# A change to a kernel

A Trainium2 kernel in raw Bass. Each change is traced through the code before it is run; then its result is given, and at the end why.

## The inputs

The reference program's inputs, by name, type and shape:

~~~text
x: float32 [2, 1024, 256]
ctx_1024: float32 [2, 77, 256]
mask_Bx1xSxS2_bk1: bool [2, 1, 1024, 77]
mask_Bx1xSxS2_ik1: int32 [2, 1, 1024, 77]
mask_BxSxS2_ik1: int32 [2, 1024, 77]
mask_BxS2_bf1: bool [2, 77]
L0_xattn_Wq: float32 [256, 256]
L0_xattn_bq: float32 [256]
L0_xattn_Wk: float32 [256, 256]
L0_xattn_bk: float32 [256]
L0_xattn_Wv: float32 [256, 256]
L0_xattn_bv: float32 [256]
L0_xattn_Wo: float32 [256, 256]
L0_xattn_bo: float32 [256]
L0_ffn_gate_w: float32 [8, 256]
L0_ffn_gate_b: float32 [8]
L0_ffn_expert_w: float32 [8, 256, 256]
L0_ffn_expert_b: float32 [8, 256]
L1_xattn_wq: float32 [256, 256]
L1_xattn_wk: float32 [256, 256]
L1_xattn_wv: float32 [256, 256]
L1_xattn_wo: float32 [256, 256]
L1_xattn_bo: float32 [256]
L1_ffn_rhs: float32 [256, 256]
L2_xattn_gamma: float32 [256]
L2_xattn_beta: float32 [256]
L2_ffn_gate_weight: float32 [8, 256]
L2_ffn_e_score_correction_bias: float32 [8]
L2_ffn_gate_proj: float32 [8, 128, 256]
L2_ffn_up_proj: float32 [8, 128, 256]
L2_ffn_down_proj: float32 [8, 256, 128]
L3_xattn_Wq: float32 [256, 1024]
L3_xattn_Wk: float32 [256, 256]
L3_xattn_Wv: float32 [256, 256]
L3_xattn_Wo: float32 [1024, 256]
L3_xattn_rel_pos_bias: float32 [16, 768]
L3_ffn_router_w: float32 [256, 8]
L3_ffn_router_b: float32 [8]
L3_ffn_w1: float32 [8, 256, 1024]
L3_ffn_b1: float32 [8, 1024]
L3_ffn_w2: float32 [8, 1024, 256]
L3_ffn_b2: float32 [8, 256]
L3_ffn_ow1: float32 [256, 1024]
L3_ffn_ob1: float32 [1024]
L3_ffn_ow2: float32 [1024, 256]
L3_ffn_ob2: float32 [256]
~~~

## The kernel

This version passes the check below. Parts that the changes do not touch are left out, as marked.

~~~python
import numpy as np
import concourse.bass as bass
from concourse import mybir
from contextlib import ExitStack
F32 = mybir.dt.float32
F32R = mybir.dt.float32r
BF16 = mybir.dt.bfloat16
I32 = mybir.dt.int32
U8 = mybir.dt.uint8
ALU = mybir.AluOpType
ACT = mybir.ActivationFunctionType
AX = mybir.AxisListType
P = 128
NT = 16
TB = 8
D = 256
CL = 77
HC = 8 * CL
QC = 4 * CL
NEG = -float(2 ** 50)
MAGIC = 12582912.0
NJ = 23
CAP = 320
OVER = 2048 - CAP
NS3 = 8 * CAP + OVER
NE3 = 8
# ... lines 27 to 40 left out
class Token:
    __slots__ = ("sem", "v", "t")
    def __init__(self):
        self.sem, self.v, self.t = None, None, None
class Past:
    def __init__(self, tok):
        self.tok = tok
    @property
    def v(self):
        return self.tok.v
    t = 0.0
class Steps:
# ... lines 53 to 58 stand in the diff
class Clock:
    W = 4096 / 1.2
# ... lines 61 to 66 left out
    def run(self, t, cost, act):
        while cost > 0:
            self.at(t)
            left = max((self.k + 1) * self.W - t, 0.01)
            rate = 1.0 if self.fast else 2.0
            part = min(left, cost * rate)
            self.busy += part * act / cost
            act -= act * (part / rate) / cost
            cost -= part / rate
            t += part
            if cost < 1e-6:
                break
        return t
class Lane:
    def __init__(self, sem, box):
        self.sem, self.n, self.prog, self.seen, self.box = sem, 0, [], {}, box
        self.t, self.clock = 0.0, None
    def wait(self, *toks):
        for k in toks:
            if k is None:
                continue
            if isinstance(k, list):
# ... lines 89 to 97 stand in the diff
    def own(self):
        self.n += 1
        return self.sem, self.n, 1
# ... lines 101 to 130 stand in the diff
    def get(self):
        while not self.q:
            yield
        return self.q.pop(0)
    def free(self, i, *toks):
        self.q.append((i, list(toks)))
    def after(self, *toks):
# ... lines 138 to 146 stand in the diff
            return ctx.enter_context(nc.sbuf_tensor("s_" + name, shape, dt))
        def under(name, cols, skip=0, dt=F32R):
# ... lines 149 to 151 left out
        def sem(name):
            return ctx.enter_context(nc.semaphore("q_" + name))
        box = Steps()
        PE, AC, DV, PO, SP = (Lane(sem(n), box) for n in ("pe", "act", "dve", "pool", "sp"))
        PE.clock = Clock()
        ps = ctx.enter_context(nc.psum_tensor("ps", [P, 8, 512], F32))
        X = sb("X", [P, NT, D])
        XN = sb("XN", [P, NT, D])
        XNT = sb("XNT", [P, 2, 2, 512])
        KS0 = under("KS0", 2464)
        KQ = sb("KQ", [P, 2464])
        PB = sb("PB", [P, 3, 640])
# ... lines 164 to 193 left out
        VAUG = sb("VAUG", [P, 2, 16, 17])
        LG = sb("LG", [P, 2, 8, 8])
        RT = sb("RT", [P, 2, 12, 64])
        RV = sb("RV", [P, 2, 24, 8])
        SLOT = sb("SLOT", [P, 2, 2, 8], I32)
        EIDF = sb("EIDF", [P, 2, 24])
        EID = sb("EID", [P, 2, 24], I32)
        CNT3 = sb("CNT3", [1, 20], I32)
        BASE = sb("BASE", [P, 5, 9])
        FULL = sb("FULL", [P, 3, 8])
        EIDE = sb("EIDE", [1, NE3], I32)
        B1E = sb("B1E", [P, 2, 8])
        MB3 = sb("MB3", [P, 4, 45], BF16)
        IDX = sb("IDX", [P, 8, 16], I32)
        ST = sb("ST", [P, 4, 24])
# ... lines 209 to 220 left out
        OB = sb("OB", [P, P], BF16)
        MB = sb("MB", [P, 2, 84], BF16)
        RSQ = sb("RSQ", [P, 2, 256], BF16)
# ... lines 224 to 237 left out
        T = {}
        counts = {}
        dsem = {}
        def arrives(key):
            if key not in dsem:
                dsem[key] = sem("d_" + key)
            def counter():
                counts[key] = counts.get(key, 0) + 16
                return dsem[key], counts[key], 16
            return counter
        def dma(lane, key, o, i, cost=480.0):
            n = 4
            for st, c in o.ap:
                n *= c
            return lane.put(cost, lambda e: e.dma_start(o, i), arrives(key), lambda t: box.moved(t, n))
# ... lines 253 to 257 left out
        def need(*key):
            key = key if len(key) > 1 else key[0]
            while key not in T:
                yield
            return T[key]
        def needs(keys):
            out_ = []
# ... lines 265 to 330 left out
        rXS, rXST, rYB, rHB, rHT = Ring(2), Ring(2), Ring(3), Ring(2), Ring(2)
        def bank(g, cols=512, parts=P, off=0):
            return ps[0:parts, 4 + g, off:off + cols]
        def mm(o, l, r, start, stop, n, dt="f", mark=False, tp=None):
            array = {"f": 4, "r": 1, "b": 1}[dt] * n / 2.4
            cost = max(array, {"f": 214.0, "r": 107.0, "b": 30.0}[dt]), array
            f = lambda e: e.matmul(o, l, r, start=start, stop=stop)
            if mark:
                return PE.do(cost, f, late=230.0)
            PE.quiet(cost, f)
        def tr(o, i, parts=P, mark=False):
            f = lambda e: e.transpose(o, i, IDN[0:parts, 0:parts])
            if mark:
                return PE.do((107.0, 107.0), f, late=230.0)
            PE.quiet((107.0, 107.0), f)
        def act(o, i, fn, n, **kw):
            return AC.do(50 + n / 1.2 + 45 * len(kw), lambda e: e.activation(o, i, fn, **kw))
        def tt(o, a, b_, op, n):
            return DV.do(65 + n / 0.96, lambda e: e.tensor_tensor(o, a, b_, op=op))
        def ts(o, a, s1, s2, op0, op1, n):
            cost = 65 + n / 0.96 + (0 if isinstance(s1, float) else 62)
            return DV.do(cost, lambda e: e.tensor_scalar(o, a, s1, s2, op0=op0, op1=op1)) if op1 is not None else \
                DV.do(cost, lambda e: e.tensor_scalar(o, a, s1, None, op0=op0))
        def stt(o, a, s, b_, op0, op1, n):
            return DV.do(65 + n / 0.96 + (0 if isinstance(s, float) else 62), lambda e: e.scalar_tensor_tensor(o, a, s, b_, op0=op0, op1=op1))
        def red(o, a, op, n, negate=False):
            return DV.do(65 + n / 0.96, lambda e: e.tensor_reduce(o, a, axis=AX.X, op=op, negate=negate))
        def vcopy(o, a, n):
            return DV.do(65 + n / 0.96, lambda e: e.tensor_copy(o, a))
        def recip(o, a, n):
            return DV.do(65 + 6.4 * n, lambda e: e.reciprocal(o, a))
        def pts(o, a, s1, s2, op0, op1, n):
            return PO.do(200 + n / 1.2, lambda e: e.tensor_scalar(o, a, s1, s2, op0=op0, op1=op1))
        def ptt(o, a, b_, op, n):
            return PO.do(150 + 2.5 * n / 1.2, lambda e: e.tensor_tensor(o, a, b_, op=op))
        ZSRC = XST[:, :, :, :].rearrange("p a b c -> p (a b c)")
        ONF = HB[0:33, 0, 0, :]
        def consts():
            fills = [(ONF, 1.0), (VAUG[0:CL, :, :, 16:17], 1.0), (PB[:, :, HC:640], 0.0), (OB[:, :], 1.0), (ZROW, 0.0),
                     (CN[0:CL, :, D:D + 1], 1.0), (MB[:, :, :], 0.0), (MB3[:, :, :], 0.0), (BASE[:, 0, 0:8], 0.0), (BASE[:, 0, 8:9], float(8 * CAP)), (BR[:, :].bitcast(F32), 0.0)]
            for k, (o, v) in enumerate(fills):
                f = PO.do(1400 if k == 10 else 200, lambda e, o=o, v=v: e.memset(o, v))
                PO.wait(f)
# ... lines 374 to 391 left out
        def zeros():
            for b in range(2):
                old = []
                for t in range(8 * b, 8 * b + 8):
                    old += yield from need("p0", t)
                for r in (rGA, rXS, rXST, rYB, rHB, rHT):
                    r.after(old)
                PO.wait(old)
            z = PO.do(400, lambda e: e.memset(ZSRC[:, 0:D], 0.0))
            SP.wait(z)
            for k in range(2):
                T["zero", k] = dma(SP, f"z{k}", xs_d[k].rearrange("(p r) d -> p (r d)", p=P), bc(ZSRC[:, 0:1], [[0, NJ], [1, D]]))
            none = ZSRC[:, D:D + P].bitcast(I32)
            z = PO.do(300, lambda e: e.memset(none, NOROW))
            SP.wait(z)
            whole = NR3 // P * P
            dma(SP, "z2", tok3_d[0:whole, :].rearrange("(p r) d -> p (r d)", p=P), bc(none[:, 0:1], [[0, NR3 // P], [1, P]]))
            T["zero", 2] = dma(SP, "z2", tok3_d[whole:, :], none[0:NR3 - whole, :])
            rXST.after(T["zero", 0], T["zero", 1], T["zero", 2])
            yield
        def ln4(src, toks, dst, wfree):
# ... lines 413 to 446 left out
            AC.wait(wfree, k)
# ... lines 448 to 465 left out
        def xn_turn(b, c, k):
# ... lines 467 to 469 left out
            for i in range(2):
# ... lines 471 to 475 left out
                AC.wait(fr, p)
# ... lines 477 to 483 left out
        def kv01(l, b):
# ... lines 485 to 498 left out
            rest, held = PB[:, e, 0:QC], PB[:, e, QC:HC].bitcast(F32R)
            if l == 0:
# ... lines 501 to 503 left out
                AC.wait(a)
# ... lines 505 to 507 left out
            else:
                AC.wait(p, ef)
# ... lines 510 to 526 left out
            AC.wait(p, T.get(("va", b)), T["fill"])
# ... lines 528 to 546 left out
        def lnq01(l, b, c):
# ... lines 548 to 553 left out
            for h in range(2):
# ... lines 555 to 558 left out
                AC.wait(p, fr)
                for j in range(2):
                    own = slice(64 * j, 64 * j + 64)
                    o, i = QS[q][own, 2 * h + j, :], ps[own, 4 + g, :]
                    if l == 0:
                        AC.wait(T["vec"])
# ... lines 565 to 569 left out
                for j in range(2):
                    own, other = slice(64 * j, 64 * j + 64), slice(64 - 64 * j, 128 - 64 * j)
# ... lines 572 to 581 left out
        def softmax(sl, mask):
# ... lines 583 to 593 left out
            AC.wait(a)
# ... lines 595 to 597 left out
        def turn(e, tok):
            u, uf = yield from rPT.get()
            g, gf = yield from gen.get()
            PE.wait(gf, tok)
            for j in range(4):
                p = tr(bank(g, 128, off=128 * j), PB[:, e, 128 * j:128 * j + 128], mark=j == 3)
            AC.wait(uf, p)
# ... lines 605 to 611 left out
            AC.wait(uf, p)
# ... lines 613 to 617 left out
        def att01(l, t, h):
# ... lines 619 to 632 left out
            sl, sf = yield from sco.get()
# ... lines 634 to 642 left out
            e, tok = yield from softmax(sl, p)
# ... lines 644 to 664 left out
        def tail01(l, t):
# ... lines 666 to 674 left out
            AC.wait(p, uf)
# ... lines 676 to 692 left out
        def first_max(v, oh, tmp, m, n, idx, tok, g=8):
            DV.wait(tok)
# ... lines 695 to 714 left out
        def logits(b, c, layer, wi, bias):
            k = yield from xn_chunk(b, c, layer)
            s, done, pt = yield from xn_turn(b, c, k)
            g, gf = yield from gen.get()
            PE.wait(gf, done, T["cst2"])
            for i in range(4):
                for k in range(2):
                    p = mm(bank(g, 8, off=8 * i), XNT[:, s, k, 128 * i:128 * i + 128], GW[:, wi, k, :], k == 0, k == 1, 8, mark=i + k == 4)
            rXNT.free(s, p)
            xfree[b, c] = pt
            DV.wait(p, T.get(("lgfree", b)), T["cst2"])
            o = LG[:, b, 4 * c:4 * c + 4, :]
            src = bank(g, 32).rearrange("p (t e) -> p t e", e=8)
            if bias is None:
                a = vcopy(o, src, 32)
            else:
                a = tt(o, src, bc(GB[:, bias:bias + 1], [[0, 4], [1, 8]]), ALU.add, 32)
            gen.free(g, a)
            T["lg", layer, b, c] = a
            yield
        def all_logits(b, layer):
            return [(yield from need("lg", layer, b, 0)), (yield from need("lg", layer, b, 1))]
        def dispatch(b, layer, oh1, oh2, tok):
            DV.wait(tok, T.get(("mbfree", b)), T["fill2"])
# ... lines 739 to 761 left out
            first = RV[:, b, 9, :]
# ... lines 763 to 780 left out
            sl = vcopy(SLOT[:, b, :, :], sf, 16)
            t3 = XST_E(b)
            a = tt(t3, bc(end[0:1, :], [[0, NJ], [1, 8]]), cst(C_END, [[8, NJ], [1, 8]], 1), ALU.is_le, NJ * 8)
            DV.wait(a)
            yield
            a = red(EIDF[0:1, b, 0:NJ], t3, ALU.add, NJ * 8)
            DV.wait(a, T.get(("eidfree", b)))
            yield
            T["eid", layer, b] = ts(EID[0:1, b, 0:NJ], EIDF[0:1, b, 0:NJ], 7.0, None, ALU.min, None, NJ)
            yield
            PO.wait(sl, T["zero", b], T.get(("xsfree", b)), T["xn", layer, b, 0], T["xn", layer, b, 1])
            sc = []
            for t in range(8):
                for k in range(2):
                    sc = scatter(f"sc{b}", xs_d[b], XN[:, 8 * b + t, :], SLOT[:, b, k, t:t + 1])
                yield
            T["xs", layer, b] = sc
# ... lines 798 to 806 left out
        def weights0():
            raw = R2[:, 0:4096]
            d = dma(SP, "ew", raw.rearrange("p (k n) -> p k n", k=2), I["ew"].rearrange("(k p) n -> p k n", p=P))
            T["eb"] = dma(SP, "eb", EB, I["eb"])
            yield
            for b in range(2):
                AC.wait((yield from need("bvuse", b)))
            AC.wait(d, (yield from need("br", 0)), (yield from need("mk", 0)), (yield from need("ub")), (yield from need("ones")))
            for k in range(2):
                for j in range(4):
                    part = slice(2048 * k + 512 * j, 2048 * k + 512 * j + 512)
                    a = act(EWH[k][j], raw[:, part], ACT.Copy, 512)
                    yield
                    DV.wait(a)
                    a = tt(EWL[:, part], raw[:, part], EWH[k][j].bitcast(F32), ALU.subtract, 512)
                    yield
            DV.wait(T["cst2"])
            h = vcopy(GWR[:, :, 0:8], GW[:, 0], 16)
            DV.wait(h)
            T["ew"] = [a, tt(GWR[:, :, 8:16], GW[:, 0], GWR[:, :, 0:8].bitcast(F32), ALU.subtract, 16)]
            yield
        def gates0(b, c):
# ... lines 829 to 833 left out
            for i in range(2):
# ... lines 835 to 839 left out
                AC.wait(fr, p)
# ... lines 841 to 853 left out
            for i in range(4):
                own = slice(128 * i, 128 * i + 128)
# ... lines 856 to 875 left out
            AC.wait(d)
# ... lines 877 to 894 left out
        def prod0(t):
# ... lines 896 to 903 left out
            AC.wait(p, uf)
# ... lines 905 to 915 left out
            own = slice(128 * i, 128 * i + 128)
# ... lines 917 to 938 left out
        def route2(b):
# ... lines 940 to 942 left out
            AC.wait(lg)
# ... lines 944 to 994 left out
        regs = {}
        def expert(layer, b, j):
# ... lines 997 to 1006 left out
            PE.wait(eid, [Past(k) for k in rf])
# ... lines 1008 to 1012 left out
            AC.wait(p, uf)
# ... lines 1014 to 1028 left out
            AC.wait(p, hf)
# ... lines 1030 to 1042 left out
            AC.wait(p, tf)
# ... lines 1044 to 1054 left out
            if j % 2:
                AC.wait(p, yf)
# ... lines 1057 to 1073 left out
        def combine(layer, b, t):
# ... lines 1075 to 1080 left out
            PO.wait(sf, ys)
# ... lines 1082 to 1097 left out
        def rhs_quant():
# ... lines 1099 to 1116 left out
            for k in range(2):
# ... lines 1118 to 1121 left out
                AC.wait(p)
# ... lines 1123 to 1134 left out
            AC.wait(p)
# ... lines 1136 to 1142 left out
        def quant(b, c):
# ... lines 1144 to 1167 left out
            for i in range(4):
# ... lines 1169 to 1174 left out
                AC.wait(p, uf)
# ... lines 1176 to 1195 left out
        def att2(b, c):
# ... lines 1197 to 1213 left out
            AC.wait(a, ef)
# ... lines 1215 to 1225 left out
            AC.wait(p, uf)
# ... lines 1227 to 1231 left out
            for i in range(4):
                g, gf = yield from gen.get()
                PE.wait(gf, a, T["fill2"], T["cst2"])
# ... lines 1235 to 1243 left out
            for i in range(4):
                PO.wait(T["xn", 4, b, c], T["cst2"])
# ... lines 1246 to 1262 left out
        def prep3():
# ... lines 1264 to 1286 left out
            for b in range(2):
# ... lines 1288 to 1313 left out
                AC.wait(p, z1)
# ... lines 1315 to 1340 left out
                for h in range(2):
                    for j in range(5):
# ... lines 1343 to 1347 left out
                        AC.wait(p, used)
# ... lines 1349 to 1359 left out
        def ln3(b, c):
            k = yield from xn_chunk(b, c, 6)
            s, done, pt = yield from xn_turn(b, c, k)
            xfree[b, c] = pt
            T["q3", b, c] = (s, done)
            T["q3use", b, c] = []
        def att3(t, h):
# ... lines 1367 to 1373 left out
            if h == 0:
                rb, rf = yield from rRB.get()
                SP.wait(rf, T["prep3"])
# ... lines 1377 to 1397 left out
            PO.wait(a)
# ... lines 1399 to 1405 left out
            AC.wait(p, wf)
# ... lines 1407 to 1409 left out
            sl, sf = yield from sco.get()
# ... lines 1411 to 1433 left out
            AC.wait(a, rf)
# ... lines 1435 to 1442 left out
            PO.wait(a)
# ... lines 1444 to 1448 left out
            PE.wait(gf, toks, T["vwo", b])
            for j in range(5):
                p = mm(bank(g, D), PT[:, u, 128 * j:128 * j + 128], VWO[:, b, h, j, :], j == 0, j == 4, D, mark=j == 4)
            rPT.free(u, p)
            T["vwouse", t, h] = p
            yield
            if h == 1:
                yield from need("x65", t)
            DV.wait(p, T.get(("x65", t)))
            a = tt(X[:, t, :], X[:, t, :], bank(g, D), ALU.add, D)
# ... lines 1459 to 1464 left out
        def keep3(b, c):
            t0 = 8 * b + 4 * c
            rows = x7_d[P * t0:P * t0 + 512, :].rearrange("(t p) d -> p t d", p=P)
            k = yield from need("xn", 7, b, c)
            xs = []
            for t in range(t0, t0 + 4):
                xs.append((yield from need("x", 7, t)))
            SP.wait(xs)
            dma(SP, f"x7{b}", rows[:, :, D:2 * D], X[:, t0:t0 + 4, :])
            SP.wait(k)
            T["x7", b, c] = dma(SP, f"x7{b}", rows[:, :, 0:D], XN[:, t0:t0 + 4, :])
            yield
        def prefix(out_, mask, n, tok):
            PE.wait(tok, T["ub"], T["fill2"])
# ... lines 1479 to 1483 left out
        def route3(b, c):
            k = 2 * b + c
            lg = yield from need("lg", 7, b, c)
            own = slice(32 * c, 32 * c + 32)
# ... lines 1488 to 1527 left out
            if k == 1:
                full, first, more = (FULL[:, j, :] for j in range(3))
# ... lines 1530 to 1554 left out
                x = ts(full, full, 128.0, None, ALU.mult, None, 8)
                y = ts(more, first, 128.0, float(NS3), ALU.mult, ALU.add, 8)
                DV.wait(x, y)
                yield
                x = tt(first, cst(C_E320, [[1, 8]]), full, ALU.subtract, 8)
                DV.wait(x)
                yield
                x = tt(more, more, first, ALU.subtract, 8)
                DV.wait(x)
                yield
            n = 8 if b == 0 else 4
            own, t0 = (slice(0, 64), 0) if b == 0 else (own, 4 * c)
            rn = lambda j: RV[:, b, j, t0:t0 + n]
            oh = RT[:, b, 0, own].rearrange("p (t e) -> p t e", e=8)
            for j in range(3 if b == 0 else 2):
                x = tt(RT[:, b, 3 + j, own].rearrange("p (t e) -> p t e", e=8), oh, bc(FULL[:, j, 0:1], [[0, n], [1, 8]]), ALU.mult, 8 * n)
# ... lines 1571 to 1589 left out
            DV.wait(x, T.get(("slotfree", b)))
            yield
            x = tt(SLOT[:, b, 0, t0:t0 + n], rn(4), rn(7 if b == 0 else 6), ALU.add, n)
            if k == 3:
                DV.wait(e)
                v = ts(FULL[:, 1, :], BASE[:, 4, 0:8], float(CAP), None, ALU.min, None, 8)
                DV.wait(v)
                tt(CNT3[0:1, 8:16], FULL[0:1, 1, :], FULL[0:1, 0, :], ALU.subtract, 8)
                T["cnt3", 1] = ts(CNT3[0:1, 16:17], BASE[0:1, 4, 8:9], -float(8 * CAP), None, ALU.add, None, 1)
            yield
            PO.wait(x, T["zero", 2], T["cst2"])
            for t in range(t0, t0 + n):
                sc = scatter(f"sc{b}", tok3_d, CST[:, C_TOK + 8 * b + t:C_TOK + 8 * b + t + P].bitcast(I32), SLOT[:, b, 0, t:t + 1])
                yield
            if c == 1:
                T["slots3", b] = sc
            T["xn7use", b, c] = a
        XS3 = [ATT[:, :, :].rearrange("p a d -> p (a d)"), OT[:, :, :, :].rearrange("p a k n -> p (a k n)")] + [KQ[:, 512 * k:512 * k + 512] for k in range(4)]
        CNF = CN[:, :, :].rearrange("p b d -> p (b d)")
        XT3 = [v.rearrange("p (k n) -> p k n", k=2) for v in [CNF[:, 256 * k:256 * k + 256] for k in range(2)] + [XNT[:, a, k, 256 * j:256 * j + 256] for a in range(2) for k in range(2) for j in range(2)]]
        HT3 = [r[:, o:o + 1024].rearrange("p (m n) -> p m n", m=8) for r, o in ((R2, 4096), (R2, 5120), (R3, 0), (R3, 1024), (R4, 0), (R4, 1024))]
        FW = [R2[:, 0:4096], FWB[:, :], R1[:, 0:4096], R1[:, 4096:8192], XN[:, :, :].rearrange("p t d -> p (t d)")]
        rXS3, rXT3, rHT3, wide, rB2, rIDX = Ring(2), Ring(2), Ring(2), Ring(4), Ring(2), Ring(8)
        def chunks_of(x, early):
            if early:
                return [(x, P * x, NS3 + P * x, P, True)]
            n = CAP if x < 8 else OVER
            return [(x, c, CAP * x + c, min(P, n - c), False) for c in range(0, n, P)]
        order3 = (0, 1, 8, 2, 3, 4, 5, 6, 7)
        slot3 = dict(zip(order3, (2, 3, 4, 0, 1, 2, 3, 0, 1)))
        over = chunks_of(8, False)
        late3 = chunks_of(0, False) + chunks_of(1, False)
# ... lines 1622 to 1624 left out
        def weights3(x, early):
# ... lines 1626 to 1655 left out
            if early:
# ... lines 1657 to 1660 left out
                b1 = B1E[:, x % 2, :]
                SP.wait(fr)
                dyn(f"fw{s}", b1, lambda: I["b1"][:, bass.ds(regs["x", x], 1), :].rearrange("p o m -> p (o m)"), P * 8)
            else:
                def of(name):
                    return I[name][x:x + 1] if x < 8 else I["o" + name].unsqueeze(0)
                b1 = B1[:, x, :]
            SP.wait(fr, qf, T["va", 0], T["va", 1])
# ... lines 1669 to 1680 left out
        def dyn(key, o, i, n):
            return SP.put(480.0, lambda e: e.dma_start(o, i()), arrives(key), lambda t: box.moved(t, 4 * n))
        def load_eide(e, x):
# ... lines 1684 to 1691 stand in the diff
                    DV.wait((yield from need("rsquse", b)))
                PE.wait(DV.do(200, lambda e: e.memset(Z3, 0.0)))
                rXS3.after(*(yield from needs([("w1use", t) for t in range(NT)])))
# ... lines 1695 to 1711 stand in the diff
                    for h in range(2):
                        use.append((yield from need("vwouse", t, h)))
                rXS3.q += [(i, use) for i in range(2, 6)]
                lg = yield from needs([("lg", 7, b, c) for b in range(2) for c in range(2)])
                rXT3.q += [(i, lg) for i in range(2, 10)]
                rHT3.q += [(i, use) for i in range(2, 6)]
# ... lines 1718 to 1737 stand in the diff
            SP.wait(jf, [T["slots3", b] for b in range(1 if early else 2)])
            d = dma(SP, f"ix{j}", IDX[0:n, j, :], tok3_d[r0:r0 + n, 0:16])
# ... lines 1740 to 1742 left out
            PO.wait(sf, d, [T["x7", b, h] for b in range(1 if early else 2) for h in range(2)])
            rows = x7_d[0:TB * P if early else NT * P, :]
            d = gather(f"x3{s}", rows, XS3[s][0:n, :], idx, bounds_check=rows.shape[0] - 1, oob_is_err=False)
# ... lines 1746 to 1755 stand in the diff
            v, vf = yield from rHT3.get()
            ht = []
            ring, first = (gen, 4) if early else (wide, 0)
            for q in range(2):
                g, gf = yield from ring.get()
# ... lines 1761 to 1775 stand in the diff
            rXT3.free(u, p)
            g, gf = yield from gen.get()
            PE.wait(gf, ht)
            fns = [lambda e, m=m, g=g: e.matmul(bank(g, D, n), HT3[v][:, m, 0:n], w2[:, m, :], start=m == 0, stop=False) for m in range(8)]
            fns.append(lambda e, g=g: e.matmul(bank(g, D, n), ONES[:, 0:n], br, start=False, stop=True))
            p = when(x, c, early, 8 * 427 + 107, bank(g, D, n), *fns)
            rHT3.free(v, p)
            each(("done3", x, early), len(chunks_of(x, early)), p)
# ... lines 1784 to 1790 stand in the diff
            d = scatter(f"o3{s}", out_rows, y, idx, bounds_check=NT * P - 1, oob_is_err=False)
            rXS3.free(s, d)
# ... lines 1793 to 1803 stand in the diff
            T["cts"] = ts(CTS[:, :, :, :], CT[:, :, :, :], 1.0 / 16, None, ALU.mult, None, 308)
            for w, n in enumerate(("L1_wk", "L1_wv", "L1_wq", "L1_wo")):
                T["w1", w] = dma(SP, f"w1{w}", W1[:, w], I[n].rearrange("(k p) n -> p k n", p=P))
            d = dma(PO, "m1", MK[:, 1, :], I["m1T"], cost=1040)
            yield
            DV.wait(d)
            T["mk", 1] = ts(MK[:, 1, :], MK[:, 1, :], 0.0, NEG, ALU.is_equal, ALU.mult, 1024)
            yield
            yield from rhs_quant_after()
# ... lines 1813 to 1815 left out
        def loads2():
            use = []
            for b in range(2):
                for c in range(2):
                    use += yield from need("qdone", 0, b, c)
            PO.wait(use)
            d = dma(PO, "m2", MK[:, 0, :], I["m2T"], cost=1040)
            DV.wait(d)
            yield
            T["mk", 2] = ts(MK[:, 0, :], MK[:, 0, :], 0.0, NEG, ALU.is_equal, ALU.mult, 1024)
            yield
        def loads3():
            use = []
            for t in range(NT):
                use += yield from need("p0", t)
            SP.wait(use, (yield from need("rawfree")))
            dma(SP, "gu", GU, I["gu"].rearrange("(k p) e n -> p k e n", p=P))
            T["gu"] = dma(SP, "gu", DN, I["dn"].rearrange("e p n -> p e n"))
            yield
        def prep3_after():
            yield from need("rhs")
            SP.wait((yield from need("mk", 2)))
# ... lines 1838 to 1898 stand in the diff
        def begin(op):
            t = op[0].t
            for k in op[1]:
                if k.v is None:
                    return None
# ... lines 1904 to 1918 stand in the diff
            for a in list(active):
                if a[3]:
                    continue
                box.ops, box.held = [], a[4]
# ... lines 1923 to 1931 left out
            best = None
            for a in active:
                if not a[3]:
                    continue
# ... lines 1936 to 1942 stand in the diff
                ops = best[1][3]
                n = 1
                while n < len(ops) and ops[n][0] is ops[0][0] and not ops[n][1]:
                    n += 1
                take(ops[:n])
                del ops[:n]
            elif not moved:
# ... lines 1950 to 1956 stand in the diff
                SP.play(e)
            @block.gpsimd
            def _(e):
                PO.play(e)
            @block.scalar
            def _(e):
                AC.play(e)
            @block.vector
            def _(e):
                DV.play(e)
            @block.tensor
            def _(e):
# ... lines 1969 to 2040 left out
    I = {k: nc.dram_tensor(f"in_{k}_dram", v.shape, mybir.dt.from_np(v.dtype), kind="ExternalInput").ap() for k, v in L.items()}
# ... lines 2042 to 2045 left out
~~~

## The check

Each version is built for the chip and then run in the instruction-level simulator with its race detector on. The run must end, and the outputs must be finite and agree with the reference within bounds. A version can fail by a data race, a semaphore race, a deadlock, NaN or inf, wrong values, a read of memory that it has not written, or a refusal by the build. The simulator fills memory that was never written with NaN and refuses most reads of bytes that still belong to an earlier tile.

## Change 1, to the kernel above

~~~diff
--- before.py
+++ after.py
@@ -53,6 +53,7 @@
     def __init__(self):
         self.ops, self.held = [], {}
         self.bus = 0.0
+        self.regs = {}
     def moved(self, start, n):
         self.bus = max(self.bus, start + 1100.0) + n / 360
         return self.bus + 900.0
@@ -89,9 +90,9 @@
                 self.wait(*k)
                 continue
             self.box.held.setdefault(self, []).append(k)
-    def put(self, cost, fn, counter=None, late=0.0):
+    def put(self, cost, fn, counter=None, late=0.0, case=None):
         tok = Token() if counter is not None else None
-        self.box.ops.append((self, self.box.held.pop(self, []), cost, fn, counter, tok, late))
+        self.box.ops.append((self, self.box.held.pop(self, []), cost, fn, counter, tok, late, case))
         return tok
     def quiet(self, cost, fn):
         self.put(cost, fn)
@@ -101,30 +102,39 @@
     def do(self, cost, fn, late=120.0):
         return self.put(cost, fn, self.own, late)
     def commit(self, op):
-        _, waits, cost, fn, counter, tok, late = op
+        _, waits, cost, fn, counter, tok, late, case = op
         start = self.t
+        need = {}
         for k in waits:
             if isinstance(k, Past):
                 continue
             start = max(start, k.t)
             if self.seen.get(k.sem, 0) < k.v:
-                self.seen[k.sem] = k.v
-                self.prog.append((0, k.sem, k.v))
+                need[k.sem] = max(need.get(k.sem, 0), k.v)
+        if case is None:
+            self.seen.update(need)
         self.t = self.clock.run(start, *cost) if self.clock else start + cost
-        if counter is None:
-            self.prog.append((1, fn, None, 0))
-        else:
+        inc = 0
+        if counter is not None:
             tok.sem, tok.v, inc = counter()
             tok.t = late(self.t) if callable(late) else self.t + late
-            self.prog.append((1, fn, tok.sem, inc))
+        self.prog.append((list(need.items()), fn, tok and tok.sem, inc, case))
     def play(self, eng):
-        for kind, a, *b in self.prog:
-            if kind == 0:
-                eng.wait_ge(a, b[0])
-            else:
-                i = a(eng)
-                if b[0] is not None and i is not None:
-                    i.then_inc(b[0], b[1])
+        def run(waits, fn, sem, inc):
+            for w in waits:
+                eng.wait_ge(*w)
+            i = fn(eng)
+            if sem is not None and i is not None:
+                i.then_inc(sem, inc)
+        for waits, fn, sem, inc, case in self.prog:
+            if case is None:
+                run(waits, fn, sem, inc)
+                continue
+            a, b, other = case
+            with eng.If_lt(self.box.regs[a], self.box.regs[b]):
+                run(waits, fn, sem, inc)
+            with eng.Else():
+                run([], other, sem, inc)
 class Ring:
     def __init__(self, n):
         self.q = [(i, []) for i in range(n)]
@@ -138,9 +148,9 @@
         self.q = [(i, t + list(toks)) for i, t in self.q]
 def bc(ap, dims):
     return bass.AP(tensor=ap.tensor, offset=ap.offset, ap=[list(ap.ap[0])] + [list(d) for d in dims])
-TUNE = dict(w=((0, 6, 0), (9, 3, 5), (6, 4, 5), (0, 7, 0), (0, 4, 0)), prio=(1, 0, 2, 3, 4), pen=(100.0, 0.0, 0.0), spen=(0.0, 0.0, 0.0, 8000.0, 0.0), lead=(7, 6, 7),
-            like=(1.0, 0.7, 0.3, 0.2))
-def build_model(nc, I, out, last=8, tune=TUNE):
+TUNE = dict(w=((0, 6, 0), (9, 3, 5), (6, 4, 5), (0, 10, 0), (0, 4, 0)), prio=(1, 0, 2, 3, 4), lead=(7, 6, 7), like=(1.0, 0.7, 0.3, 0.2),
+            pen={**{(n, k): 100.0 for n in ("prod0", "route2", "expert", "combine", "route3") for k in (1, 2)}, ("ffn3", 3): 8000.0, ("ffn3", 4): 1000.0})
+def build_model(nc, I, out, tune=TUNE):
     ctx = ExitStack()
     with ctx:
         def sb(name, shape, dt=F32):
@@ -1684,8 +1694,9 @@
             r = e.alloc_register(f"x{x}")
             e.reg_load(r, EIDE[0:1, x:x + 1])
             regs["x", x] = e.snap(r, min_val=0, max_val=7)
-        creg = {}
-        Z3 = RSQ[:, :, :].rearrange("p k n -> p (k n)")
+        creg = box.regs
+        cells = {}
+        Z3 = RSQ[:, 0, 0:2]
         def counts3(k):
             if k == 0:
                 for b in range(2):
@@ -1695,17 +1706,20 @@
                 rXT3.after(*(yield from needs([("x", 5, t) for t in range(NT)])))
                 rHT3.after(*(yield from needs([("guuse", b) for b in range(2)])))
             n = yield from need("cnt3", k)
-            PE.wait(n)
-            def load(e):
+            def load(lane, e):
                 for x in range(9 if k else 1):
-                    creg["n", x, k == 0] = e.alloc_register(f"n{k}{x}")
-                    e.reg_load(creg["n", x, k == 0], CNT3[0:1, 8 * k + x:8 * k + x + 1])
+                    creg[lane, "n", x, k == 0] = e.alloc_register(f"n{k}{x}")
+                    e.reg_load(creg[lane, "n", x, k == 0], CNT3[0:1, 8 * k + x:8 * k + x + 1])
                 if k == 0:
                     for c in range(0, OVER, P):
-                        creg["c", c] = e.alloc_register(f"c{c}")
-                        e.reg_mov(creg["c", c], c)
-            T["creg", k] = PE.put((4000.0, 0.0), load, lambda: (None, 0, 0))
-            yield
+                        creg[lane, "c", c] = e.alloc_register(f"c{c}")
+                        e.reg_mov(creg[lane, "c", c], c)
+            for lane in (PE, AC, DV):
+                lane.wait(n, T["va", 0], T["va", 1])
+                cost = 4000.0 if k else 2000.0
+                T["creg", k, lane] = Past(lane.put((cost, 0.0) if lane is PE else cost, lambda e, lane=lane: load(lane, e), lambda: (None, 0, 0)))
+                yield
+            T["creg", k] = True
             if k == 1:
                 use = []
                 for t in range(NT):
@@ -1718,20 +1732,36 @@
                 wide.after(use)
                 T["late3"] = True
                 yield
+        def likely(x, c, early):
+            return 1.0 - x / NE3 if early else tune["like"][3 if x == 8 else c // P]
+        def case_of(lane, x, c, early):
+            return (lane, "c", c), (lane, "n", 0 if early else x, early)
         def when(x, c, early, cost, o, *fns):
             def both(e):
-                with e.If_lt(creg["c", c], creg["n", 0 if early else x, early]):
+                a, b = case_of(PE, x, c, early)
+                with e.If_lt(creg[a], creg[b]):
                     for f in fns:
                         i = f(e)
                     i.then_inc(PE.sem, 1)
                 with e.Else():
-                    e.matmul(o, OB[:, 0:o.shape[0]], Z3[:, 0:o.shape[-1]], start=True, stop=True).then_inc(PE.sem, 1)
-            likely = 1.0 - x / NE3 if early else tune["like"][3 if x == 8 else c // P]
-            return PE.put((300.0 + cost * likely, cost * likely), both, PE.own, 230.0)
+                    e.matmul(o[:, 0:2], OB[:, 0:o.shape[0]], Z3, start=True, stop=True).then_inc(PE.sem, 1)
+            cost *= likely(x, c, early)
+            return PE.put((300.0 + cost, cost), both, PE.own, 230.0)
+        def some_of(lane, x, c, early, cost, *fns):
+            def all_(e):
+                for f in fns:
+                    i = f(e)
+                return i
+            idle = VAUG[0:1, 1 if lane is DV else 0, :, :].rearrange("p h d -> p (h d)")
+            cells[lane] = cells.get(lane, 0) + 1
+            o = idle[:, cells[lane]:cells[lane] + 1]
+            other = (lambda e: e.activation(o, idle[:, 0:1], ACT.Copy)) if lane is AC else (lambda e: e.tensor_copy(o, idle[:, 0:1]))
+            lane.wait(T["creg", 0 if early else 1, lane])
+            return lane.put(300.0 + cost * likely(x, c, early), all_, lane.own, 120.0, (*case_of(lane, x, c, early), other))
         def ffn3(x, c, r0, n, early):
             for b in range(1 if early else 2):
                 yield from need("slots3", b)
-            k = yield from need("creg", 0 if early else 1)
+            yield from need("creg", 0 if early else 1)
             if not early:
                 yield from need("late3")
             j, jf = yield from rIDX.get()
@@ -1746,10 +1776,10 @@
             yield
             u, uf = yield from rXT3.get()
             g, gf = yield from gen.get()
-            PE.wait(gf, d, Past(k))
+            PE.wait(gf, d, T["creg", 0 if early else 1, PE])
             p = when(x, c, early, 214, bank(g, 256), *[lambda e, h=h, g=g: e.transpose(bank(g, n, off=128 * h), XS3[s][0:n, 128 * h:128 * h + 128], IDN[0:n, 0:n]) for h in range(2)])
             AC.wait(p, uf)
-            xt = act(XT3[u][:, :, 0:n], bank(g, 256).rearrange("p (h n) -> p h n", h=2)[:, :, 0:n], ACT.Copy, 2 * n)
+            xt = some_of(AC, x, c, early, 50 + 2 * n / 1.2, lambda e, g=g: e.activation(XT3[u][:, :, 0:n], bank(g, 256).rearrange("p (h n) -> p h n", h=2)[:, :, 0:n], ACT.Copy))
             gen.free(g, xt)
             yield
             w1, w2, b1, br, fw = yield from need("fw", x, early)
@@ -1761,15 +1791,13 @@
                 o = ps[:, first + g, :]
                 PE.wait(gf, xt, fw)
                 p = when(x, c, early, 8 * max(4 * n / 2.4, 214), o, *[lambda e, m=m, k=k, o=o, q=q: e.matmul(o[:, 128 * m:128 * m + n], w1[:, k, 128 * (4 * q + m):128 * (4 * q + m) + 128], XT3[u][:, k, 0:n], start=k == 0, stop=k == 1) for m in range(4) for k in range(2)])
-                for m in range(4):
-                    i, bias = o[:, 128 * m:128 * m + n], b1[:, 4 * q + m:4 * q + m + 1]
-                    h = HT3[v][:, 4 * q + m, 0:n]
-                    if q == 0:
-                        AC.wait(p, vf)
-                        a = act(h, i, ACT.Relu, 180, bias=bias)
-                    else:
-                        DV.wait(p, vf)
-                        a = ts(h, i, bias, 0.0, ALU.add, ALU.max, n)
+                io = [(HT3[v][:, 4 * q + m, 0:n], o[:, 128 * m:128 * m + n], b1[:, 4 * q + m:4 * q + m + 1]) for m in range(4)]
+                if q == 0:
+                    AC.wait(p, vf)
+                    a = some_of(AC, x, c, early, 980, *[lambda e, k=k: e.activation(k[0], k[1], ACT.Relu, bias=k[2]) for k in io])
+                else:
+                    DV.wait(p, vf)
+                    a = some_of(DV, x, c, early, 1040, *[lambda e, k=k: e.tensor_scalar(k[0], k[1], k[2], 0.0, op0=ALU.add, op1=ALU.max) for k in io])
                 ring.free(g, a)
                 ht.append(a)
                 yield
@@ -1784,7 +1812,7 @@
             yield
             y = XS3[s][0:n, D:2 * D]
             DV.wait(p, d)
-            a = tt(y, y, bank(g, D, n), ALU.add, D)
+            a = some_of(DV, x, c, early, 332, lambda e, g=g: e.tensor_tensor(y, y, bank(g, D, n), op=ALU.add))
             gen.free(g, a)
             yield
             PO.wait(a)
@@ -1793,11 +1821,6 @@
             rIDX.free(j, d)
             yield
         out_rows = out.rearrange("t p d -> (t p) d")
-        def store(t):
-            a = yield from need("x", last, t)
-            SP.wait(a)
-            T["out", t] = dma(SP, "out", out[t], X[:, t, :])
-            yield
         def loads():
             yield from need("kx", 0, 1)
             DV.wait(T["cst"])
@@ -1838,61 +1861,44 @@
             yield from prep3()
         def stream(b):
             out_ = []
-            def attention(l, f, n, c):
+            def add(cls, name, task):
+                out_.append((cls, name, task))
+            def attention(name, l, c):
                 for t in range(8 * b + 4 * c, 8 * b + 4 * c + 4):
-                    out_.extend((2, f(*l, t, h)) for h in range(2))
-                    if n is not None:
-                        out_.append((2, n(*l, t)))
-            def experts(layer):
-                out_.extend((0, expert(layer, b, j)) for j in range(NJ))
-                out_.extend((0, combine(layer, b, t)) for t in range(8))
-            out_ += [(1, kv01(0, b))]
+                    for h in range(2):
+                        add(2, name, att01(l, t, h) if l < 2 else att3(t, h))
+                    if l < 2:
+                        add(2, f"tail{l}", tail01(l, t))
+            add(1, "kv0", kv01(0, b))
             for c in range(2):
-                out_.append((1, lnq01(0, b, c)))
-                attention((0,), att01, tail01, c)
-                if last >= 2:
-                    out_.append((1, gates0(b, c)))
-                    out_.extend((0, prod0(t)) for t in range(8 * b + 4 * c, 8 * b + 4 * c + 4))
-            if last >= 3:
-                out_.append((1, kv01(1, b)))
-                for c in range(2):
-                    out_.append((1, lnq01(1, b, c)))
-                    attention((1,), att01, tail01, c)
-                    if last >= 4:
-                        out_.append((1, quant(b, c)))
-                    if last >= 5:
-                        out_.append((1, att2(b, c)))
-                    if last >= 6:
-                        out_.append((1, logits(b, c, 5, 1, None)))
-            if last >= 6:
-                out_.append((0, route2(b)))
-                experts(5)
-            if last >= 7:
-                for c in range(2):
-                    out_.append((1, ln3(b, c)))
-                    attention((), att3, None, c)
-                    if last >= 8:
-                        out_.append((1, logits(b, c, 7, 2, 16)))
-                        out_.append((0, route3(b, c)))
-                        out_.append((2, keep3(b, c)))
+                add(1, "lnq0", lnq01(0, b, c))
+                attention("att0", 0, c)
+                add(1, "gates0", gates0(b, c))
+                for t in range(8 * b + 4 * c, 8 * b + 4 * c + 4):
+                    add(0, "prod0", prod0(t))
+            add(1, "kv1", kv01(1, b))
+            for c in range(2):
+                add(1, "lnq1", lnq01(1, b, c))
+                attention("att1", 1, c)
+                add(1, "quant", quant(b, c))
+                add(1, "att2", att2(b, c))
+                add(1, "logits2", logits(b, c, 5, 1, None))
+            add(0, "route2", route2(b))
+            for j in range(NJ):
+                add(0, "expert", expert(5, b, j))
+            for t in range(8):
+                add(0, "combine", combine(5, b, t))
+            for c in range(2):
+                add(1, "ln3", ln3(b, c))
+                attention("att3", 3, c)
+                add(1, "logits3", logits(b, c, 7, 2, 16))
+                add(0, "route3", route3(b, c))
+                add(2, "keep3", keep3(b, c))
             return out_
-        def joint():
-            out_ = [consts(), weights0(), loads(), zeros()]
-            if last >= 5:
-                out_.append(loads2())
-            if last >= 6:
-                out_.append(loads3())
-            if last >= 7:
-                out_.append(prep3_after())
-            if last >= 8:
-                out_ += [weights3(x, True) for x in range(NE3)] + [weights3(x, False) for x in order3]
-            return out_
-        def early():
-            return [counts3(0)] + [ffn3(*c) for x in range(NE3) for c in chunks_of(x, True)] if last >= 8 else []
-        def ends():
-            if last >= 8:
-                return [counts3(1)] + [ffn3(*c) for c in late3]
-            return [store(t) for t in range(NT)]
+        joint = [(1, "consts", consts()), (1, "weights0", weights0()), (1, "loads", loads()), (1, "zeros", zeros()), (1, "loads2", loads2()), (1, "loads3", loads3()), (1, "prep3", prep3_after())]
+        joint += [(1, "weights3", weights3(x, True)) for x in range(NE3)] + [(1, "weights3", weights3(x, False)) for x in order3]
+        late = [(1, "counts3", counts3(1))] + [(1, "ffn3", ffn3(*c)) for c in late3]
+        early = [(1, "counts3", counts3(0))] + [(1, "ffn3", ffn3(*c)) for x in range(NE3) for c in chunks_of(x, True)]
         def take(ops):
             for op in ops:
                 op[0].commit(op)
@@ -1904,15 +1910,15 @@
                 t = max(t, k.t)
             return t
         take(box.ops)
-        streams = [(k, cls, [x for c, x in s if c == cls]) for k, s in enumerate((
-            [(1, x) for x in joint()], stream(0), stream(1), [(1, x) for x in ends()], [(1, x) for x in early()])) for cls in range(3)]
+        streams = [(k, cls, [(name, x) for c, name, x in s if c == cls]) for k, s in enumerate((joint, stream(0), stream(1), late, early)) for cls in range(3)]
         active = []
         pend = [s[2] for s in streams]
         seq = 0
         while any(pend) or active:
             for i, (k, cls, left) in enumerate(streams):
                 while left and sum(a[1] == i for a in active) < tune["w"][k][cls]:
-                    active.append([(cls, tune["prio"][k], seq), i, left.pop(0), [], {}])
+                    name, task = left.pop(0)
+                    active.append([(cls, tune["prio"][k], seq), i, task, [], {}, tune["pen"].get((name, k), 0.0)])
                     seq += 1
             active.sort(key=lambda a: a[0])
             moved = False
@@ -1936,7 +1942,7 @@
                 t = begin(a[3][0])
                 if t is None:
                     continue
-                t += tune["pen"][a[0][0]] + tune["spen"][a[1] // 3]
+                t += a[5]
                 if best is None or t < best[0]:
                     best = (t, a)
             if best is not None:
@@ -1950,7 +1956,7 @@
                 raise RuntimeError("no task can go on: " + str(active))
         for k, v in counts.items():
             if k == "out" or k[0:2] in ("ys", "sc", "z0", "z1", "z2", "x7", "o3"):
-                SP.prog.append((0, dsem[k], v))
+                SP.prog.append(([(dsem[k], v)], lambda e: None, None, 0, None))
         with nc.Block() as block:
             @block.sync
             def _(e):
~~~

### Trace

1. Hunks in order.
- `Steps` gains `regs`. `put`/`commit`/`play` carry a `case`. A conditional operation puts its waits and instructions under `If_lt`, and its `Else` is `run([], other, sem, inc)`.
- `TUNE`: late window 7 to 10, and penalties keyed by name and stream. `last` goes.
- `creg` becomes `box.regs`. `Z3` shrinks to `RSQ[:, 0, 0:2]`.
- `counts3` loads registers on PE, AC and DV.
- `when` writes two columns in its else arm. `some_of` is new and writes cells of `VAUG`.
- `ffn3`: the XT3 copy, both HT3 groups and the final add become conditional.
- `store` is removed. Streams carry names. The tail entries take the new tuple form.

2. The tuples. `put` appends eight fields and `commit` unpacks eight. `prog` holds five and `play` unpacks five. The tail entry `([(dsem[k], v)], lambda e: None, None, 0, None)` has five. For the register load the counter gives `(None, 0, 0)`, so `sem` is None and nothing is incremented. `both` returns None after its own `then_inc`, so PE is not incremented twice. These agree.

3. Does a conditional wait get recorded as seen when it may not run? `if case is None: self.seen.update(need)` keeps it out, so a later unconditional operation repeats the wait. That bookkeeping is right for the lane itself.

4. Register keys. `load` writes `(lane, "n", x, k == 0)` and `(lane, "c", c)`. `case_of` reads `(lane, "n", 0 if early else x, early)` and `(lane, "c", c)`. Early c runs 0, 128, ..., 896; late c is 0, 128, 256; overflow c is 0 to 1664. `range(0, OVER, P)` with OVER = 1728 gives 0 to 1664, 14 values. Each lane allocates 1 + 14 + 9 = 24 registers here, the number PE already used. Each lane's load waits on `n`, so CNT3 is written first.

5. Who writes the idle cells? `idle` is partition 0 of one half of VAUG, 16 * 17 = 272 fp32. Chunks: 8 early, 8 * 3 = 24 late, 14 overflow, 46 in all. Two calls per lane each use cells 1 to 92. Source cell 0 is never a target, and the load waits on `T["va", 0], T["va", 1]`. Could a cell be written while PE still reads VAUG for attention? AC uses half 0, whose attention precedes `cnt3` 0. DV uses half 1, and `counts3(0)` goes on only after every `("x", 5, t)` exists, downstream of layer 1 attention, whose PSUM results DV's queue appears to have consumed by then; part of that chain is in lines left out. No fault is shown. Both operands are SBUF fp32 of one element on partition 0, legal for both engines.

6. Else matmul: `o[:, 0:2]` from bf16 OB and two bf16 columns of Z3. PE's held wait on the memset goes to PE's register load, the next PE put. The other columns are unwritten, but the XT3 copy, the HT3 groups and the final add all branch on the same count, so no reader touches them in a skipped chunk.

7. Bank reuse after a skip. AC or DV increments without waiting for `p`, so `gen.free(g, xt)` may be met before PE's else matmul. The printed next user of a bank is a PE matmul or transpose. PE completes matmuls in program order and its writes land in issue order, as the Trainium skill's PSUM page states. Later readers wait on a later PE count. This closes.

8. A taken group increments only on its last instruction. ACT and DVE are strict FIFO by the Trainium skill's TensorE page, and the members write disjoint slices with no read between them. XT3 and HT3 slots are freed on PE's `p`, which PE reaches unconditionally. No fault is found.

9. XS3 in a skipped chunk. Pool issues `d = gather(f"x3{s}", rows, XS3[s][0:n, :], idx, ...)`. Later come `DV.wait(p, d)`, the add, `PO.wait(a)`, and `scatter(f"o3{s}", out_rows, y, idx, ...)` with `y = XS3[s][0:n, D:2 * D]`. Does anything else make the scatter wait for the gather? Before the change DV's add always waited on `d`, so `a` carried it. Now that wait lies in `waits`, which run only in the taken arm. The else arm copies a VAUG cell and increments DV. Between gather and scatter Pool has only `PO.wait(a)`.

10. Values for a skipped overflow chunk, slot s = 2. Gather increments x3 from 0 to 16. Let DV be N-2 before this chunk. DV's q = 1 group is skipped and makes N-1; its add is skipped and makes N. Neither waits on x3 or on PE. Pool sees DV >= N and issues the scatter, which reads 256 columns of XS3[2] that the gather names as destination. PE does wait on `d` in front of its own branch, but the skipped DV operations do not wait on PE. An unrelated taken DV operation between, depending on a PE instruction after this chunk's transposes, could restore the order by accident.

11. Does the common Pool queue order the two? The Trainium skill's DMA page says two DMAs through one engine or queue are not ordered and that the completion semaphore is the ordering to use. So it does not.

12. Further reach. `rXS3.free(s, d)` and `rIDX.free(j, d)` carry the scatter's token. The next gather into slot 2 waits on that scatter's o3 count. The next IDX load waits on it too.

13. Does a skipped chunk move any byte? Its indices are presumably all out of range, with `oob_is_err=False`, so no row may move and values stay right. Whether the detector counts the nominal footprint is not shown. The index reads and semaphore increments occur regardless.

14. Window of 10: `rIDX` has 8 slots and XS3 at most 6. Each chunk takes IDX, then XS3, XT3, HT3 in that order, so no cycle appears. For x < 3 `slot3`, streams and class lists keep their old order. Callers that may pass `last` are left out.

15. Weighing. The lost edge from gather to scatter in skipped chunks is the only fault found, and it depends on runs of skipped chunks with no taken DV work between. Values, build and NaN show no fault. If the detector orders Pool DMAs or ignores rows that do not move, the version passes. The forecast is a data race on XS3, with real doubt.

Verdict before the run: it fails with a data race (chance of passing: 46 in 100).

### Result

The version failed with a data race.

~~~text
RaceCondition: Single-core race (core 0)
READ(s_KQ) without proper synchronization with prior op WRITE(s_KQ) that updates q_d_x32 to 32, but this READ only waited on q_d_x32 >= 16. Both are SDMA packets (numbered per (queue, engine) ring, over the whole run, in the order their producers registered them): prior is packets on SWDGE queue 0 (qPoolDynamic) engines 0,1,2,3,4,5,6,7,8,9,10,11,12,13,14,15 (#95 on engine 0); current is packets on SWDGE queue 0 (qPoolDynamic) engines 0,1,2,3,4,5,6,7,8,9,10,11,12,13,14,15 (#97 on engine 0): same ring (engine 0), but no packet from #95 up to (not including) #97 carries DMB, and a bit on the late [cut]
Prior Instruction I-1149 :  PL DMACopy out=[dt.float32@s_KQ_set:[[2464, 128], [1, 512]]] in=[dt.float32@x7_set:[[512, 1024], [1, 512]], dt.int32@s_IDX_set+64:[[128, 128], [1, 1]], R[Pool_val_1023_1147]] queue=qPoolDynamic mode=Copy oob_is_err=False cce_op=AluOpType.bypass single_packet=False ant_dge_precooked=False  update:S[q_d_x32]+=16
Current Instruction I-1157 :  PL DMACopy out=[dt.float32@out_0_dram_set:[[256, 2048], [1, 256]]] in=[dt.float32@s_KQ_set+256:[[2464, 128], [1, 256]], dt.int32@s_IDX_set+64:[[128, 128], [1, 1]], R[Pool_val_2047_1155]] queue=qPoolDynamic mode=Copy oob_is_err=False cce_op=AluOpType.bypass single_packet=False ant_dge_precooked=False  update:S[q_d_o32]+=16
~~~

## Trying a fix

Steps 9 to 11 found it. Gather I-1149 takes q_d_x32 to 32; scatter I-1157 reads the same s_KQ rows, yet only q_d_x32 >= 16 orders it. `PO.wait(a)` must also name `d`: that wait stands outside the branch and covers both arms. The message is cut after "late".

~~~diff
--- before.py
+++ after.py
@@ -1816,5 +1816,5 @@
             gen.free(g, a)
             yield
-            PO.wait(a)
+            PO.wait(a, d)
             d = scatter(f"o3{s}", out_rows, y, idx, bounds_check=NT * P - 1, oob_is_err=False)
             rXS3.free(s, d)
~~~

Pool now waits for the gather's full count before every scatter, so the slot's next gather and the reload of `IDX` also come after it. The wait names an earlier Pool DMA and adds no cycle. What remains is a second hidden fault: ring tokens in `uf` or `vf` that a skipped AC or DV operation drops, or the idle cells of `VAUG`. PE order likely covers the former. Chance of passing: 80 in 100.

The patched version passed the check.

The run confirms that the gather-to-scatter edge was the one fault this check reports; the patched version was not run on a chip. The patch cures it: the wait now stands before every scatter, but a taken chunk already had this order through DV, so only skipped chunks gain an ordering. What it gives up is Pool going past a skipped chunk before its gather has landed. The change's conditional work stays. The forecast's view that PE order covers the dropped ring tokens rested partly on left-out lines.

## Why change 1 failed

The deciding rule is in the Trainium skill's DMA page: a DMA that reads what an earlier DMA writes must be issued after a wait on the earlier one's completion semaphore, and a shared queue is no substitute. Before the change DV's add always waited on `d`, so `PO.wait(a)` carried that order.

Harm on a chip is unclear. A skipped chunk probably carries only out-of-range indices, so no row would move.

The trace in hindsight. The forecast was right. Steps 9 to 11 decided it, and they hold. Step 10's example took an overflow chunk going from 0 to 16, while the bound of 1023 in the reported gather marks an early chunk, whose gather reaches 32; the mechanism is the same. The result settles step 15's doubt: the checker neither orders this gather and this scatter by queue nor let this pair pass for rows that might not move. Step 12's tokens stay those of the scatter, and in the patched version that scatter waits for the gather. Step 13 rested on a guess about index contents, and steps 5 and 14 partly on left-out lines.

To carry over. When an operation and its waits move under a runtime branch whose other arm still signals, list every later instruction that relied on those waits through its semaphore, and check that each is still ordered after what the waits named, by a wait of its own or by another path that holds in both arms.
